# A change to a kernel

A Trainium2 kernel in raw Bass. Each change is traced through the code before it is run; then its result is given, and at the end why.

## The inputs

From the reference program:

~~~python
kernel_name = 'mk_xattn_seq_d2_seqx_r4_0f86f0'
~~~

The reference program's inputs, by name, type and shape:

~~~text
x: float32 [4, 512, 512]
ctx_2048: float32 [4, 64, 512]
mask_BxS2_bf1: bool [4, 64]
mask_BxS2_ik0: int32 [4, 64]
L0_xattn_ln1_w: float32 [512]
L0_xattn_ln1_b: float32 [512]
L0_xattn_q_w: float32 [512, 512]
L0_xattn_q_b: float32 [512]
L0_xattn_k_w: float32 [512, 512]
L0_xattn_k_b: float32 [512]
L0_xattn_v_w: float32 [512, 512]
L0_xattn_v_b: float32 [512]
L0_xattn_cproj_w: float32 [512, 512]
L0_xattn_cproj_b: float32 [512]
L0_xattn_ln2_w: float32 [512]
L0_xattn_ln2_b: float32 [512]
L0_xattn_fc_w: float32 [512, 2048]
L0_xattn_fc_b: float32 [2048]
L0_xattn_proj_w: float32 [2048, 512]
L0_xattn_proj_b: float32 [512]
L1_xattn_q_w: float32 [512, 512]
L1_xattn_q_b: float32 [512]
L1_xattn_kv_w: float32 [512, 1024]
L1_xattn_kv_b: float32 [1024]
L1_xattn_out_w: float32 [512, 512]
L1_xattn_out_b: float32 [512]
L1_xattn_postnorm_w: float32 [512]
L1_xattn_mlp_w1: float32 [512, 2048]
L1_xattn_mlp_b1: float32 [2048]
L1_xattn_mlp_w2: float32 [2048, 512]
L1_xattn_mlp_b2: float32 [512]
~~~

## The kernel

This version passes the check below. Parts that the changes do not touch are left out, as marked.

~~~python
from contextlib import ExitStack
import concourse.bass as bass
from concourse import mybir
F32 = mybir.dt.float32
F32R = mybir.dt.float32r
U8 = mybir.dt.uint8
I32 = mybir.dt.int32
ACT = mybir.ActivationFunctionType
ALU = mybir.AluOpType
AX_X = mybir.AxisListType.X
ds = bass.ds
P = 128
B, S, D = 4, 512, 512
C = 64
H, HD = 16, 32
INNER = 4 * D
KT = D // P
TT = S // P
HG = P // HD
G = H // HG
# ... lines 21 to 30 left out
ONE = 1
# ... lines 32 to 35 left out
        self.before = mlp_units
# ... lines 37 to 45 left out
EARLY = H - HG
# ... lines 47 to 81 left out
FIRST = ([f"nT{k}" for k in range(KT)] + ["nC", "nQ0", "nK0", "nKC0", "nQ1", "nK1", "nKC1"]
         + [f"nV{t}" for t in range(TT - 1)] + ["nR00"] + [f"nV{t}" for t in range(TT - 1, TT + 1)])
def first_max(t, part):
    at = 2 * t + part
    if t == TT - 1:
# ... lines 87 to 93 stand in the diff
    out = ["Q2"] + p(0) + ["Q3"] + n("T0") + p(1) + n("T1")
    out += n("T2") + p(2) + n("T3") + p(3) + n("Q0", "Q1")
    return out + ([f"O{t}" for t in range(TT)] if last else [])
FRONT, BODY, REAR = "front", "body", "rear"
UNITS0 = {FRONT: results0(True, False), BODY: results0(False, False), REAR: results0(False, True)}
USES0 = len(UNITS0[BODY])
BEGIN0 = {FRONT: len(FIRST0), BODY: len(FIRST0) + len(UNITS0[FRONT]) - USES0}
BEGIN0[REAR] = BEGIN0[BODY]
def use0(u, kind=None):
    return FIRST0.index(u) if kind is None else BEGIN0[kind] + UNITS0[kind].index(u)
def since(b, per, n):
    return b * per + ((max(n, 0) if isinstance(b, int) and b == 0 else n) + ONE)
# ... lines 106 to 108 left out
def use1(u, last=False, first=False):
    return FIRST.index(u) if first else len(FIRST) + BODIES1[last].index(u)
def split1(u, last=False, first=False):
# ... lines 112 to 127 left out
def at(base, b, per, n):
    return b * per + (base + max(n, 0) + ONE)
def program(nc, x, ctx, mask_bool, mask_int, w, x1, xm, x2, q_parts, k_parts, out):
    es = ExitStack()
    with es:
        def sb(name, shape, dt):
            return es.enter_context(nc.sbuf_tensor(name, shape, dt))
        started = []
        def sem(name):
            started.append(es.enter_context(nc.semaphore(name)))
            return started[-1]
        bank = [es.enter_context(nc.psum_tensor(f"bank{i}", [P, 512], F32)) for i in range(8)]
        W = sb("W", [P, 4, 2, KT, D], F32R)
        raw = sb("raw", [P, 2, D], F32)
        ident = sb("ident", [P, P], F32)
        cols = sb("cols", [P, 80], F32)
# ... lines 144 to 156 left out
        FA = sb("FA", [P, max(NF_ATT, NF_MLP)], F32)
# ... lines 158 to 164 left out
        nT = rows_[0:H // 2, :].rearrange("p (s a n) -> p s a n", s=2, a=2)
        zeros = rows_[H:H + 1, :].bitcast(F32)
        ones = rows_[33:34, :].bitcast(F32)
        pick = rows_[C:C + EARLY, :].bitcast(F32)
        pick_last = rows_[3 * HD:3 * HD + HG * TT, :].bitcast(F32)
# ... lines 170 to 175 left out
        VP = VP_.rearrange("p (t h n) -> p t h n", t=5, h=H)
# ... lines 177 to 194 left out
        xT0 = xT0_.rearrange("p (h k n) -> p h k n", h=2, k=KT)
# ... lines 196 to 202 left out
        hm_, mx_, sm_, rc_, tok0_, res0_, ex_, pn_, ct0_, wk_ = cut(FA, [
# ... lines 204 to 206 left out
        tok0 = tok0_.rearrange("p (t n) -> p t n", t=TT)
# ... lines 208 to 213 left out
        first_w = [t.rearrange("p (k n) -> p k n", k=KT) for t in (wk_, pn_, res0_, wk_)]
# ... lines 215 to 225 left out
        ident_ready = sem("ident_ready")
        par_loaded = sem("par_loaded")
        par_turned = sem("par_turned")
        consts = sem("consts")
# ... lines 230 to 264 left out
        raw_loaded = [es.enter_context(nc.semaphore(f"raw_loaded{i}")) for i in range(2)]
        w0_loaded = [sem(f"w0_loaded{i}") for i in range(4)]
        mask_loaded = sem("mask_loaded")
        zeroed = sem("zeroed")
        w0_hi = sem("w0_hi")
        w0_kv = sem("w0_kv")
        w0_qo = sem("w0_qo")
# ... lines 272 to 281 left out
        g_hi = sem("g_hi")
        g_lo = sem("g_lo")
# ... lines 284 to 299 stand in the diff
        mask2f = ex_[0:1, 576:576 + B * C]
        def tokens(t):
            return t.rearrange("b (t p) d -> p b t d", p=P)
        tok_loaded = sem("tok_loaded")
# ... lines 304 to 309 left out
        pb0_full = sem("pb0_full")
        pb0_free = sem("pb0_free")
# ... lines 312 to 317 stand in the diff
        q_hi_ready = sem("q_hi_ready")
        kh_ready = sem("kh_ready")
        kl_ready = sem("kl_ready")
        k_spread = sem("k_spread")
# ... lines 322 to 340 left out
        passed = sem("passed")
        def wait_apart(eng, *waits):
            for sem_, v in waits:
                eng.wait_ge(sem_, v)
            eng.sem_inc(passed, 1)
        block = es.enter_context(nc.Block())
        @block.sync
        def _(sp):
            def inputs0(nb):
                sp.dma_start(tok0, tokens(x)[:, ds(nb, 1), :, :]).then_inc(tok_loaded, 16)
            def weights0(i):
# ... lines 352 to 375 stand in the diff
            def tokens_ahead(L, q):
                sp.dma_start(raws[L.index][q], tokens((x1, x2)[L.index])[:, q // 2, (q % 2) * HALF:(q % 2 + 1) * HALF, :])\
                    .then_inc(nt_loaded[q % 4], 16)
            def attention0():
                src, dst = tokens(x), tokens(x1)
                def residual(b, t):
                    sp.dma_start(res0[:, t:t + 1, :], src[:, ds(b, 1), t:t + 1, :]).then_inc(res_loaded, 16)
                def store(b, t):
# ... lines 384 to 390 stand in the diff
                            sp.wait_ge(pb0_free, since(b, USES0, use0(f"pO{t}", kind) + 1))
# ... lines 392 to 394 left out
                        if kind == REAR and t == 0:
                            wait_apart(sp, (w0_qo, 2 * KT + ONE))
                            for q in range(4):
                                tokens_ahead(LAYERS[0], q)
                    if kind == REAR:
                        for t in range(TT):
                            sp.wait_ge(pb0_free, since(b, USES0, use0(f"O{t}", kind) + 1))
                            store(b, t)
                sp.dma_start(brow[:, :], w["cproj_b"].partition_broadcast(P)).then_inc(brow_loaded, 16)
                sp.wait_ge(w0_qo, KT + ONE)
# ... lines 405 to 408 left out
            def inputs1(nb):
                sp.dma_start(tok, tokens(xm)[:, ds(nb, 1), :, :]).then_inc(x_loaded, 16)
                sp.dma_start(ctok, ctx[ds(nb, 1), :, :].rearrange("o c d -> (o c) d")).then_inc(c_loaded, 16)
            def attention1():
                src, dst = tokens(xm), tokens(x2)
# ... lines 414 to 437 left out
                def batch(b, last):
# ... lines 439 to 451 left out
                    for c in range(G):
# ... lines 453 to 459 left out
                        turned = max_turns(c, last)
# ... lines 461 to 536 left out
            def mlp(L):
# ... lines 538 to 544 left out
                dst = tokens((xm, out)[L.index])
# ... lines 546 to 583 left out
                sp.wait_ge(layer_stored[b], 32 + ONE)
        @block.gpsimd
# ... lines 586 to 597 stand in the diff
            pool.memset(VB_[:, :].bitcast(F32), 0.0).then_inc(zeroed, 1)
            pool.wait_ge(zeroed, 4 + ONE)
            for j in range(HG):
                pool.memset(HM[j * HD:(j + 1) * HD, j:j + 1], 1.0).then_inc(zeroed, 1)
            pool.wait_ge(zeroed, 4 + HG + ONE)
# ... lines 603 to 612 left out
            def load(srcs, u, before):
                if u == 0:
                    pool.wait_ge(w_lo, before + ONE)
                    pool.dma_start(raw[:, 0, :], srcs[0]).then_inc(raw_loaded[0], 16)
                if u + 1 < len(srcs):
                    if before + u:
                        pool.wait_ge(w_lo, before + u + ONE)
                    pool.dma_start(raw[:, (u + 1) % 2, :], srcs[u + 1]).then_inc(raw_loaded[(u + 1) % 2], 16)
# ... lines 621 to 624 left out
            def rows(m, k, c0=0):
# ... lines 626 to 647 left out
            def mlp_group_weights(L, g):
# ... lines 649 to 652 left out
                if g == 0 and L.index == 0:
                    pool.wait_ge(pb0_full, since(B - 1, USES0, use0("Q3", REAR) + 1))
                elif g == 0:
                    pool.wait_ge(pb_full, at(0, B - 1, USES, use1("KC3", True) + 1))
                elif g == 1 and L.index == 0:
                    pool.wait_ge(pb0_full, since(B - 1, USES0, use0("O3", REAR) + 1))
# ... lines 659 to 663 left out
                for u in range(2 * KT):
                    load(srcs, u, before)
                    s, k = slot + u // KT, u % KT
                    split([(W[:, s, 0, k, :], W[:, s, 1, k, :])], [raw[:, u % 2, :]], u, before)
                    yield
            def mlp_weights(L, start):
                for g in range(start, NGRP):
                    for _ in mlp_group_weights(L, g):
# ... lines 672 to 682 stand in the diff
                                HM.unsqueeze(2).to_broadcast([P, HG, C]), ALU.mult)
                        last.then_inc(k_spread, 1)
                def probs(b, c):
                    for u in (2 * c, 2 * c + 1):
                        pool.wait_ge(s0_inv, since(b, 2 * G, u + 1))
                        wait_apart(pool, (pt_full, since(b, 2 * G, 2 * c - 2)))
                        pool.tensor_tensor(pn[:, u % 4, :].rearrange("p (m n) -> p m n", m=8),
                                           ex[:, u % 2, :].rearrange("p (m n) -> p m n", m=8),
                                           rc[:, u % 2, :].unsqueeze(2).to_broadcast([P, 8, C]),
                                           ALU.mult).then_inc(prob_ready, 1)
                def residual(b, ago):
                    pool.wait_ge(res_loaded, since(b, 16 * TT, 16 * TT * (1 - ago)))
                    for t in range(TT):
                        pool.tensor_tensor(res0[:, t, :], res0[:, t, :], brow[:, :], ALU.add).then_inc(res_biased, 1)
# ... lines 697 to 722 left out
            def attention1():
                def batch(b, last):
                    more = mlp_group_weights(LAYERS[1], 0) if last else None
                    for n in range(BSTEP):
                        m, r = C if STEPS[n % NSTEP][1] == TT else P, n % PRING
                        if lo_by_pool(n):
                            wait_apart(pool, (p_exp, at(0, b, BSTEP, n + 1)))
                            pool.tensor_tensor(pl[0:m, r, :], pf[0:m, r, :], ph[0:m, r, :].bitcast(F32),
                                               ALU.subtract).then_inc(p_lo_pool, 1)
                        elif not hi_by_act(n):
                            wait_apart(pool, (p_exp, at(0, b, BSTEP, n + 1)), (pv_step, at(0, b, BSTEP, n - PRING + 1)))
                            pool.tensor_scalar(ph[0:m, r, :], pf[0:m, r, :], 1.0, 0.0,
                                               ALU.mult, ALU.add).then_inc(p_hi, 1)
# ... lines 736 to 738 left out
                        if t >= 0 and at_t == 2:
                            wait_apart(pool, (xres_loaded, at(0, b, 16, 16)))
                            pool.tensor_tensor(tok[:, t, :], tok[:, t, :], brow[:, :], ALU.add).then_inc(xres_biased, 1)
                    if last:
                        for _ in more:
                            pass
                pool.wait_ge(brow_loaded, 16 * 3 + ONE)
# ... lines 746 to 757 stand in the diff
            attention1()
            mlp_weights(LAYERS[1], 1)
        @block.scalar
        def _(act):
            def sqrt_mlp(L, nb):
                wait_apart(act, (var_ready, at(base(L, 1), nb, 1, 1)))
                act.activation(sdev[:, :], mv[:, :, 1], ACT.Sqrt,
                               bias=cols[:, NPAR + L.index:NPAR + L.index + 1]).then_inc(sd_ready, 1)
# ... lines 766 to 779 left out
            def attention0():
                def sqrt(nb):
                    act.wait_ge(var0_ready, at(0, nb, 1, 1))
                    act.activation(sdev[:, :], mv[:, :, 1], ACT.Sqrt, bias=cols[:, NPAR:NPAR + 1])\
                        .then_inc(sd0_ready, 1)
                def full(b, u, kind=None):
                    n = use0(u, kind)
# ... lines 787 to 793 stand in the diff
                    act.activation(xT0[:, 0, k, :], src[:, :], ACT.Copy).then_inc(in_hi, 1)
                def context(i):
                    src = full(0, f"C{i}")
# ... lines 797 to 803 stand in the diff
                def values(b, kind):
                    act.wait_ge(v_full, b + 1 + ONE)
                    if kind != FRONT:
                        act.wait_ge(o0_full, since(b, G, 0))
                    for i in range(2):
                        for a in range(PAIRS):
                            rows, o = slice(i * C, (i + 1) * C), (2 * a + i) * HD
# ... lines 811 to 814 left out
                def q_hi(b, u, kind, of):
                    c = int(u[-1])
                    src = full(b, u, kind)
                    act.wait_ge(s0_full, since(of, 2 * G, 2 * c - 2))
                    act.activation(qg[:, c % 2, 0, :], src[:, :], ACT.Identity, bias=par("q_b", c))\
                        .then_inc(q_hi_ready, 1)
# ... lines 821 to 834 left out
                def batch(b, kind):
# ... lines 836 to 859 left out
                    if kind != FRONT:
                        act.wait_ge(pb0_full, since(b, USES0, use0("pO3", kind) + 1))
# ... lines 862 to 871 left out
                    if ahead:
                        q_hi(b, "nQ1", kind, b + 1)
                    else:
                        o_hi_(b, 3)
                        turned_mlp(LAYERS[0], 0, 2, 2)
                        turned_mlp(LAYERS[0], 0, 3, 3)
                def weights_hi(i):
# ... lines 879 to 901 stand in the diff
                    batch(b, BODY)
                batch(B - 1, REAR)
            def attention1():
                def full(b, u, last, first):
                    n = use1(u, last, first)
                    act.wait_ge(pb_full, at(0, b, USES, n + 1))
                    return bank[n % 2]
                def hi(b, u, last=False, first=False):
# ... lines 910 to 917 left out
                    if kind[0] == "T":
                        dst, src = xT[:, 0, int(kind[1:]), :], src[:, :]
                    elif kind == "C":
                        dst, src = cT[:, 0, :, :], src[:, 0:KT * C].rearrange("p (k n) -> p k n", k=KT)
                    elif kind[0] == "V":
# ... lines 923 to 926 left out
                        dst, src = VP[0:m, t, :, 0:HD], src[0:m, :].rearrange("p (h d) -> p h d", h=H)
# ... lines 928 to 1043 left out
            act.wait_ge(consts, 2 + ONE)
# ... lines 1045 to 1049 left out
        def _(dve):
            own = [0]
            def link(ins):
                own[0] += 1
                ins.then_inc(dve_own, 1)
                dve.wait_ge(dve_own, own[0] + ONE)
            def norm0(nb):
# ... lines 1057 to 1064 stand in the diff
                for t in range(TT):
                    last = dve.bn_aggr(mv[:, t, :], stats[:, t, :])
# ... lines 1067 to 1075 left out
            def norm_stats(L, nb):
# ... lines 1077 to 1088 left out
                else:
                    op.then_inc(normed, 1)
                    dve.wait_ge(normed, before + 2 + ONE)
                    dve.tensor_tensor(sdev[:, :], mv[:, :, 0], mv[:, :, 0], ALU.mult).then_inc(normed, 1)
                    dve.wait_ge(normed, before + 3 + ONE)
                    dve.tensor_tensor(mv[:, :, 1], mv[:, :, 1], sdev[:, :], ALU.add).then_inc(var_ready, 1)
# ... lines 1095 to 1097 left out
            def norm_apply(L, q):
# ... lines 1099 to 1101 left out
                for t in range(HALF):
                    i = HALF * (q % 2) + t
                    dst, src = halves[q][:, t, :], raws[L.index][q][:, t, :]
# ... lines 1105 to 1109 left out
            def turned_mlp(L, nb, u, b3=3):
                k, where = 2 * (u % 2), slice((u // 2) * HALF * P, (u // 2 + 1) * HALF * P)
                wait_apart(dve, (y_hi, at(base(L, 4), nb, 4, u + 1)))
                split_lo(yT[:, nb, 1, k:k + 2, where], bank[b3][:, :].rearrange("p (k n) -> p k n", k=2),
                         yT[:, nb, 0, k:k + 2, where], y_ready)
            def split_lo(dst, src, hi, sem_):
                dve.tensor_tensor(dst, src, hi.bitcast(F32), ALU.subtract).then_inc(sem_, 1)
            dve.memset(rows_[0:HD, :].bitcast(F32), 0.0)
            link(dve.memset(rows_[HD:2 * HD, :].bitcast(F32), 1.0))
            dve.memset(cols[:, NPAR:NPAR + 1], 1e-5).then_inc(consts, 1)
            dve.memset(cols[:, NPAR + 1:NPAR + 2], 1e-6).then_inc(consts, 1)
            dve.wait_ge(mask_loaded, 32 + ONE)
            link(dve.tensor_copy(maskf, maskr))
            link(dve.tensor_reduce(anyk[:, :], maskf.rearrange("p (b c) -> p b c", b=B), AX_X, ALU.max))
            link(dve.tensor_scalar(maskf[0:1, :], maskf[0:1, :], 1.0, BIG, ALU.subtract, ALU.mult))
            dve.tensor_copy(mask2f, mask2)
            link(dve.tensor_tensor(kbias[0:1, 0, :].rearrange("p (b c) -> p b c", b=B),
                                   maskf[0:1, :].rearrange("p (b c) -> p b c", b=B),
                                   anyk[0:1, :].unsqueeze(2).to_broadcast([1, B, C]), ALU.mult))
            link(dve.tensor_scalar(kbias[0:1, 1, :], mask2f, 0.0, -BIG, ALU.is_equal, ALU.mult))
            dve.tensor_scalar(anyk[:, :], anyk[:, :], float(SCALE0), None, ALU.mult)
# ... lines 1131 to 1147 stand in the diff
                    dve.wait_ge(c_hi, i + 1 + ONE)
# ... lines 1149 to 1164 stand in the diff
                        for a in range(PAIRS):
                            rows, o = slice(i * C, (i + 1) * C), (2 * a + i) * HD
                            last = dve.tensor_tensor(
                                VB[rows, 1, :, a, o:o + HD],
                                bank[6][0:C, :].rearrange("p (c n) -> p c n", c=G)[:, :, o:o + HD],
                                VB[rows, 0, :, a, o:o + HD].bitcast(F32), ALU.subtract)
                    last.then_inc(v_free, 1)
                def q_lo(of, u, kind=None):
                    c = int(u[-1])
                    dve.wait_ge(q_hi_ready, at(0, of, G, c + 1))
                    dve.scalar_tensor_tensor(out=qg[:, c % 2, 1, :], in0=bank[use0(u, kind) % 2][:, :],
                                             scalar=par("q_b", c), in1=qg[:, c % 2, 0, :].bitcast(F32),
                                             op0=ALU.add, op1=ALU.subtract).then_inc(pb0_free, 1)
                def less_max(b, c):
                    for u in (2 * c, 2 * c + 1):
                        s_ = bank[2 + u % 2][:, :].rearrange("p (m n) -> p m n", m=8)
                        dve.wait_ge(s0_full, since(b, 2 * G, u + 1))
                        dve.tensor_reduce(mx[:, u % 2, :], s_, AX_X, ALU.max).then_inc(s0_max, 1)
                        dve.wait_ge(s0_max, since(b, 2 * G, u + 1))
                        dve.wait_ge(prob_ready, since(b, 2 * G, u - 1))
                        dve.tensor_tensor(ex[:, u % 2, :].rearrange("p (m n) -> p m n", m=8), s_,
                                          mx[:, u % 2, :].unsqueeze(2).to_broadcast([P, 8, C]),
                                          ALU.subtract).then_inc(s0_less, 1)
                def inv_sum(b, c):
                    for u in (2 * c, 2 * c + 1):
                        dve.wait_ge(s0_exp, since(b, 2 * G, u + 1))
                        dve.tensor_reduce(sm[:, u % 2, :], ex[:, u % 2, :].rearrange("p (m n) -> p m n", m=8),
                                          AX_X, ALU.add).then_inc(s0_sum, 1)
                        dve.wait_ge(s0_sum, since(b, 2 * G, u + 1))
                        dve.reciprocal(rc[:, u % 2, :], sm[:, u % 2, :]).then_inc(s0_inv, 1)
# ... lines 1195 to 1209 left out
                def batch(b, kind):
# ... lines 1211 to 1264 left out
                    else:
                        o_lo_(b, 3)
                        turned_mlp(LAYERS[0], 0, 2, 2)
                        turned_mlp(LAYERS[0], 0, 3, 3)
                        for t in range(TT):
                            projected(b, t, f"O{t}", kind, 0)
                def weights_lo(i):
                    for k in range(KT):
                        dve.wait_ge(w0_hi, KT * (0, 2)[i] + k + 1 + ONE)
# ... lines 1274 to 1295 stand in the diff
                batch(B - 1, REAR)
            def attention1():
                def lo(b, u, last=False, first=False):
# ... lines 1299 to 1312 left out
                    elif kind[0] == "Q":
                        dve.scalar_tensor_tensor(out=qt[:, 1, :], in0=src[:, :], scalar=par("q_b1", int(kind[1:])),
                                                 in1=qt[:, 0, :].bitcast(F32), op0=ALU.add,
                                                 op1=ALU.subtract).then_inc(pb_free, 1)
                    else:
                        o, n = (S, C) if kind[1] == "C" else (0, S)
                        dve.scalar_tensor_tensor(out=kt[:, 1, o:o + n], in0=src[:, 0:n], scalar=par("k_b1", int(kind[-1])),
                                                 in1=kt[:, 0, o:o + n].bitcast(F32), op0=ALU.add,
                                                 op1=ALU.subtract).then_inc(pb_free, 1)
# ... lines 1322 to 1335 left out
                def batch(b, last):
# ... lines 1337 to 1350 left out
                    def inverse(q):
# ... lines 1352 to 1354 left out
                        part = s_early[:, q * P:(q + 1) * P]
# ... lines 1356 to 1463 left out
            def mlp(L):
                def batch(b, g, ahead):
# ... lines 1466 to 1499 left out
                    for t in range(TT):
# ... lines 1501 to 1504 left out
                        dve.tensor_tensor(a, bank[4 + t][:, :], a, ALU.add).then_inc(acc_added, 1)
# ... lines 1506 to 1513 left out
            mlp(LAYERS[1])
# ... lines 1515 to 1520 stand in the diff
                    wait_apart(pe, (normed, applied(L, 2 * nb + u // 2) + ONE))
# ... lines 1522 to 1529 left out
            def attention0():
                def free(b, u, kind=None):
                    n = use0(u, kind)
                    pe.wait_ge(pb0_free, since(b, USES0, n - 1))
                    return bank[n % 2]
# ... lines 1535 to 1544 stand in the diff
                    for k in range(KT):
                        last = pe.transpose(dst[:, k * P:(k + 1) * P], ctok0[:, i, k * P:(k + 1) * P], ident[:, :])
                    last.then_inc(pb0_full, 1)
# ... lines 1548 to 1554 stand in the diff
                                last = pe.matmul(dst[:, (c % 2) * B * C:(c % 2 + 1) * B * C],
# ... lines 1556 to 1562 stand in the diff
                        for a, d in HL:
                            last = pe.matmul(bank[6][0:C, :], cT0[:, a, k, b * C:(b + 1) * C], W[:, 2, d, k, :],
                                             start=(k == 0 and a == 0 and d == 0),
                                             stop=(k == KT - 1 and a == 1))
                    last.then_inc(v_full, 1)
# ... lines 1568 to 1575 stand in the diff
                            last = pe.matmul(dst[:, :], W[:, 0, a, k, c * P:(c + 1) * P], xT0[:, d, k, :],
                                             start=(k == 0 and a == 0 and d == 0),
                                             stop=(k == KT - 1 and a == 1))
# ... lines 1579 to 1586 stand in the diff
                            dst = bank[2 + u % 2][:, i * HG * C:(i + 1) * HG * C]
                            q = (2 * (u % 2) + i) * P
                            for a, d in HL:
                                pe.matmul(dst, qg[:, c % 2, a, q:q + P], KB[:, d, c, :],
# ... lines 1591 to 1614 left out
                def project(b, t, u, kind, ago):
                    if t == 0:
                        wait_apart(pe, (o0_lo, since(b, G, G - G * ago)))
                    dst = free(b, u, kind)
# ... lines 1619 to 1624 left out
                def batch(b, kind):
# ... lines 1626 to 1667 left out
                    if not ahead:
                        for u in (2, 3):
                            evacuated(LAYERS[0], 0, u - 1)
                            turn_mlp(LAYERS[0], 0, u, u)
                        for t in range(TT):
# ... lines 1673 to 1692 stand in the diff
                for b in range(1, B - 1):
                    batch(b, BODY)
                batch(B - 1, REAR)
            def attention1():
                U = LAYERS[1].before
                def free(b, u, last, first):
                    n = use1(u, last, first)
                    pe.wait_ge(pb_free, at(0, b, USES, n - 1))
                    return bank[n % 2]
                def project(b, u, part, parts, last=False, first=False):
# ... lines 1703 to 1705 left out
                    dst = free(b, u, last, first) if part == 0 else bank[n % 2]
# ... lines 1707 to 1751 left out
                def max_turn(b, u, nb, c, pair, last=False, first=False):
                    dst = free(b, u, last, first)
# ... lines 1754 to 1756 left out
                def batch(b, last):
# ... lines 1758 to 1779 left out
                    def output(t, ks):
                        dst = free(b, f"O{t}", last, False)
# ... lines 1782 to 1790 left out
                    def spread_inverse(k):
                        dst = free(b, f"B{k}", last, False)
# ... lines 1793 to 1801 left out
                    for c in range(G):
                        at_step = {s0 + part: (u, part, n) for s0, n, u in fillers(c, last) for part in range(n)}
                        turns = max_turns(c, last)
                        for i in range(NSTEP):
# ... lines 1806 to 1810 left out
                            if i in at_step:
                                u, part, n = at_step[i]
# ... lines 1813 to 1955 left out
~~~

## The check

Each version is built for the chip and then run in the instruction-level simulator with its race detector on. The run must end, and the outputs must be finite and agree with the reference within bounds. A version can fail by a data race, a semaphore race, a deadlock, NaN or inf, wrong values, a read of memory that it has not written, or a refusal by the build. The simulator fills memory that was never written with NaN and refuses most reads of bytes that still belong to an earlier tile.

## Change 1, to the kernel above

~~~diff
--- before.py
+++ after.py
@@ -87,7 +87,7 @@
         return range(10 + 3 * part, min(13 + 3 * part, NSTEP - SHIFT))
     return range((10 * at + 5) // 6, (10 * at + 15) // 6)
 BODIES1 = {False: results(False), True: results(True)}
-FIRST0 = ["C0", "C1", "T0", "K0", "T1", "K1", "T2", "T3", "Q0", "Q1"]
+FIRST0 = ["C0", "C1", "T0", "T1", "Q0", "Q1"]
 def results0(first, last):
     p = (lambda *ts: []) if first else (lambda *ts: [f"pO{t}" for t in ts])
     n = (lambda *us: []) if last else (lambda *us: [f"n{u}" for u in us])
@@ -284,16 +284,20 @@
         a_full = sem("a_full")
         acc_added = sem("acc_added")
         biased = sem("biased")
-        order = ["ln1_w", "ln1_b", "q_b", "v_b", "k_b", "ln2_w", "ln2_b", "fc_b",
-                 "q_b1", "k_b1", "v_b1", "post_w", "mlp_b1"]
+        order = ["ln1_w", "ln1_b", "q_b", "v_b", "k_b", "ln2_w", "ln2_b", "fc_b", "q_b1", "post_w", "mlp_b1"]
         col, at_row = {}, 0
         for name in order:
             col[name] = at_row
             at_row += (4 * D if name in ("fc_b", "mlp_b1") else D) // P
+        NROW = at_row
+        for name in ("k_b1", "v_b1"):
+            col[name] = at_row
+            at_row += D // P
         NPAR = at_row
         def par(name, k):
             return cols[:, col[name] + k:col[name] + k + 1]
-        par_rows = ex_[0:NPAR, 832:832 + P]
+        par_rows = ex_[0:NROW, 832:832 + P]
+        kv_rows = raw[0:G, 0, 0:2 * P].rearrange("p (n two) -> p two n", two=2)
         maskf = ex_[:, 0:B * C]
         maskr = ex_[:, 256:256 + B * C // 4].bitcast(U8)
         mask2 = ex_[0:1, 320:320 + B * C].bitcast(I32)
@@ -312,6 +316,11 @@
         y0_affine = sem("y0_affine")
         in_hi = sem("in_hi")
         c_hi = sem("c_hi")
+        tile_loaded = [sem(f"tile_loaded{t}") for t in range(TT)]
+        first_turned = sem("first_turned")
+        first_split = sem("first_split")
+        k_full = sem("k_full")
+        w0_q_hi = sem("w0_q_hi")
         v_full = sem("v_full")
         v_free = sem("v_free")
         v_hi = sem("v_hi")
@@ -352,24 +361,11 @@
                 sp.dma_start(first_w[i],
                              w[("k_w", "v_w", "q_w", "cproj_w")[i]].rearrange("(k p) n -> p k n", p=P))\
                     .then_inc(w0_loaded[i], 16)
-            sp.dma_start(maskr, mask_bool.rearrange("b c -> (b c)").partition_broadcast(P))\
-                .then_inc(mask_loaded, 16)
-            sp.dma_start(mask2, mask_int.rearrange("(o b) c -> o (b c)", o=1)).then_inc(mask_loaded, 16)
-            inputs0(0)
+            for t in range(TT):
+                sp.dma_start(tok0[:, t:t + 1, :], tokens(x)[:, 0:1, t:t + 1, :]).then_inc(tile_loaded[t], 16)
             sp.dma_start(ctok0, ctx.rearrange("(i b) c d -> (b c) i d", b=B // PAIRS)).then_inc(ctx_loaded, 16)
-            for name in order:
-                rows = (4 * D if name in ("fc_b", "mlp_b1") else D) // P
-                if name in ("k_b1", "v_b1"):
-                    two = w["kv_b"].rearrange("(c n two) -> two c n", n=P, two=2)
-                    with nc.allow_non_contiguous_dma(reason="kv_b interleaves k and v"):
-                        sp.dma_start(par_rows[col[name]:col[name] + rows, :],
-                                     two[int(name == "v_b1")]).then_inc(par_loaded, 16)
-                else:
-                    sp.dma_start(par_rows[col[name]:col[name] + rows, :],
-                                 w[name].rearrange("(c n) -> c n", n=P)).then_inc(par_loaded, 16)
-                if name == "ln2_b":
-                    weights0(0)
             weights0(2)
+            weights0(0)
             weights0(1)
             sp.wait_ge(w0_kv, KT + ONE)
             weights0(3)
@@ -384,7 +380,7 @@
                     sp.dma_start(dst[:, ds(b, 1), t:t + 1, :], res0[:, t:t + 1, :]).then_inc(stored, 16)
                 def batch(b, kind):
                     if kind != REAR:
-                        wait_apart(sp, (pb0_full, since(b, USES0, BEGIN0[kind] - 2)))
+                        wait_apart(sp, (pb0_full, since(b, USES0, BEGIN0[kind] - (1 if kind == FRONT else 2))))
                         inputs0(b + 1)
                     for t in range(TT):
                         if kind != FRONT:
@@ -586,12 +582,12 @@
         def _(pool):
             pool.sem_inc(ident_ready, ONE)
             pool.memset(ident[:], 0.0).then_inc(ident_ready, 1)
-            for sem_ in started:
-                if sem_ is not ident_ready:
-                    pool.sem_inc(sem_, ONE)
             pool.wait_ge(ident_ready, 1 + ONE)
             pool.affine_select(out=ident[:], in_=ident[:], compare_op=ALU.not_equal, fill=1.0,
                                base=0, pattern=[[-1, P]], channel_multiplier=1).then_inc(ident_ready, 1)
+            for sem_ in started[:len(started) // 2]:
+                if sem_ is not ident_ready:
+                    pool.sem_inc(sem_, ONE)
             pool.memset(KM_[:, :].bitcast(F32), 0.0).then_inc(zeroed, 1)
             pool.memset(HM, 0.0).then_inc(zeroed, 1)
             pool.memset(first_[:, :].bitcast(F32), 0.0).then_inc(zeroed, 1)
@@ -672,11 +668,12 @@
                         pass
             def attention0():
                 def spread(nb, b):
-                    pool.wait_ge(kl_ready, 1 + ONE)
                     if b is not None:
                         pool.wait_ge(s0_full, since(b, 2 * G, 2 * G))
-                    for h in range(2):
-                        for c in range(G):
+                    for c in range(G):
+                        if c % 2 == 0:
+                            pool.wait_ge(kl_ready, c // 2 + 1 + ONE)
+                        for h in range(2):
                             last = pool.tensor_tensor(
                                 KB[:, h, c, :].rearrange("p (j n) -> p j n", j=HG),
                                 kk[:, h, c, nb * C:(nb + 1) * C].bitcast(F32).unsqueeze(1).to_broadcast([P, HG, C]),
@@ -746,12 +743,21 @@
                 with pool.Fori(0, B - 1) as b:
                     batch(b, False)
                 batch(B - 1, True)
+            def weights_q():
+                pool.wait_ge(w0_loaded[2], 16 + ONE)
+                for k in range(KT):
+                    pool.tensor_scalar(W[:, 0, 0, k, :], first_w[2][:, k, :], 1.0, 0.0,
+                                       ALU.mult, ALU.add).then_inc(w0_q_hi, 1)
+                for k in range(KT):
+                    pool.wait_ge(w0_q_hi, k + 1 + ONE)
+                    pool.tensor_tensor(W[:, 0, 1, k, :], first_w[2][:, k, :],
+                                       W[:, 0, 0, k, :].bitcast(F32), ALU.subtract).then_inc(w0_qo, 1)
             def weights_lo(i):
                 for k in range(KT):
-                    pool.wait_ge(w0_hi, KT * (1, 3)[i] + k + 1 + ONE)
-                    pool.tensor_tensor(W[:, (0, 3)[i], 1, k, :], first_w[2 + i][:, k, :],
-                                       W[:, (0, 3)[i], 0, k, :].bitcast(F32), ALU.subtract).then_inc(w0_qo, 1)
-            weights_lo(0)
+                    pool.wait_ge(w0_hi, KT * 2 + k + 1 + ONE)
+                    pool.tensor_tensor(W[:, 3, 1, k, :], first_w[3][:, k, :],
+                                       W[:, 3, 0, k, :].bitcast(F32), ALU.subtract).then_inc(w0_qo, 1)
+            weights_q()
             attention0()
             mlp_weights(LAYERS[0], 1)
             attention_weights(LAYERS[1])
@@ -787,7 +793,11 @@
                     act.wait_ge(pb0_full, since(b, USES0, n + 1))
                     return bank[n % 2]
                 def turned(nb, b, k, kind=None):
-                    src = full(b, f"T{k}" if kind is None else f"nT{k}", kind)
+                    if kind is None and k > 1:
+                        act.wait_ge(first_turned, k - 1 + ONE)
+                        src = bank[k]
+                    else:
+                        src = full(b, f"T{k}" if kind is None else f"nT{k}", kind)
                     act.activation(src[:, :], src[:, :], ACT.Identity, bias=par("ln1_b", k),
                                    scale=par("ln1_w", k)).then_inc(y0_affine, 1)
                     act.wait_ge(y0_affine, at(0, nb, KT, k + 1))
@@ -797,7 +807,8 @@
                     act.activation(cT0[:, 0, :, i * P:(i + 1) * P], src[:, :].rearrange("p (k n) -> p k n", k=KT),
                                    ACT.Copy).then_inc(c_hi, 1)
                 def keys_hi(i):
-                    src = full(0, f"K{i}")
+                    act.wait_ge(k_full, i + 1 + ONE)
+                    src = bank[4 + i]
                     for c in (2 * i, 2 * i + 1):
                         act.activation(kk[:, 0, c, :], src[:, (c % 2) * B * C:(c % 2 + 1) * B * C], ACT.Identity,
                                        bias=par("k_b", c)).then_inc(kh_ready, 1)
@@ -879,23 +890,34 @@
                     act.wait_ge(w0_loaded[i], 16 + ONE)
                     for k in range(KT):
                         act.activation(W[:, (1, 2, 0, 3)[i], 0, k, :], first_w[i][:, k, :], ACT.Copy).then_inc(w0_hi, 1)
+                act.dma_start(maskr, mask_bool.rearrange("b c -> (b c)").partition_broadcast(P))\
+                    .then_inc(mask_loaded, 16)
+                act.dma_start(mask2, mask_int.rearrange("(o b) c -> o (b c)", o=1)).then_inc(mask_loaded, 16)
+                for name in order:
+                    rows = (4 * D if name in ("fc_b", "mlp_b1") else D) // P
+                    act.dma_start(par_rows[col[name]:col[name] + rows, :],
+                                  w[name].rearrange("(c n) -> c n", n=P)).then_inc(par_loaded, 16)
+                act.dma_start(kv_rows.rearrange("p two n -> p n two"),
+                              w["kv_b"].rearrange("(c n two) -> c n two", n=P, two=2)).then_inc(par_loaded, 16)
+                act.wait_ge(consts, 2 + ONE)
+                act.activation(cols[:, NPAR + 3:NPAR + 4], cols[:, NPAR:NPAR + 1], ACT.Sqrt)
+                sqrt(0)
                 context(0)
                 context(1)
-                sqrt(0)
-                weights_hi(0)
                 act.wait_ge(consts, 3 + ONE)
                 turned(0, 0, 0)
-                keys_hi(0)
                 turned(0, 0, 1)
-                keys_hi(1)
-                weights_hi(2)
+                weights_hi(0)
                 turned(0, 0, 2)
                 turned(0, 0, 3)
+                act.activation(cols[:, NPAR + 3:NPAR + 4], cols[:, NPAR:NPAR + 1], ACT.Exp)
+                keys_hi(0)
                 q_hi(0, "Q0", None, 0)
-                q_hi(0, "Q1", None, 0)
                 weights_hi(1)
+                keys_hi(1)
                 act.wait_ge(zeroed, 4 + ONE)
                 exp(0, 0)
+                q_hi(0, "Q1", None, 0)
                 weights_hi(3)
                 batch(0, FRONT)
                 for b in range(1, B - 1):
@@ -1057,8 +1079,11 @@
                 norm0_stats(nb)
                 norm0_apply(nb)
             def norm0_stats(nb):
-                dve.wait_ge(tok_loaded, at(0, nb, 16, 16))
+                if nb:
+                    dve.wait_ge(tok_loaded, at(0, nb - 1, 16, 16))
                 for t in range(TT):
+                    if nb == 0:
+                        dve.wait_ge(tile_loaded[t], 16 + ONE)
                     last = dve.bn_stats(stats[:, t, :], tok0[:, t, :])
                 last.then_inc(tok_normed, 1)
                 wait_apart(dve, (tok_normed, at(0, nb, 3, 1)))
@@ -1131,17 +1156,21 @@
             norm0(0)
             dve.wait_ge(par_turned, 1 + ONE)
             link(dve.tensor_copy(cols[:, 0:NPAR], bank[7][:, 0:NPAR]))
-            dve.wait_ge(ident_ready, 2 + ONE)
-            dve.tensor_copy(pick.rearrange("p (h n) -> p h n", h=H),
-                            ident[C:C + EARLY, C:C + H].unsqueeze(2).to_broadcast([EARLY, H, HD]))
-            corner = slice(3 * HD, 3 * HD + HG * TT)
-            link(dve.tensor_copy(pick_last.rearrange("p (t j n) -> p t j n", t=TT, j=HG),
-                                 ident[corner, corner].rearrange("p (j t) -> p t j", t=TT)
-                                 .unsqueeze(3).to_broadcast([HG * TT, TT, HG, HD])))
             dve.memset(cols[:, NPAR + 2:NPAR + 3], 0.0).then_inc(consts, 1)
+            def picks():
+                dve.wait_ge(ident_ready, 2 + ONE)
+                dve.tensor_copy(pick.rearrange("p (h n) -> p h n", h=H),
+                                ident[C:C + EARLY, C:C + H].unsqueeze(2).to_broadcast([EARLY, H, HD]))
+                corner = slice(3 * HD, 3 * HD + HG * TT)
+                link(dve.tensor_copy(pick_last.rearrange("p (t j n) -> p t j n", t=TT, j=HG),
+                                     ident[corner, corner].rearrange("p (j t) -> p t j", t=TT)
+                                     .unsqueeze(3).to_broadcast([HG * TT, TT, HG, HD])))
             def attention0():
                 def turned(nb, k, u, kind=None):
                     dve.wait_ge(in_hi, at(0, nb, KT, k + 1))
+                    if kind is None and k > 1:
+                        split_lo(xT0[:, 1, k, :], bank[k][:, :], xT0[:, 0, k, :], first_split)
+                        return
                     split_lo(xT0[:, 1, k, :], bank[use0(u, kind) % 2][:, :], xT0[:, 0, k, :], pb0_free)
                 def context(i):
                     part = slice(i * P, (i + 1) * P)
@@ -1149,16 +1178,13 @@
                     split_lo(cT0[:, 1, :, part], bank[use0(f"C{i}") % 2][:, :].rearrange("p (k n) -> p k n", k=KT),
                              cT0[:, 0, :, part], pb0_free)
                 def keys(i):
-                    src = bank[use0(f"K{i}") % 2]
+                    src = bank[4 + i]
                     dve.wait_ge(kh_ready, 2 * i + 2 + ONE)
                     for c in (2 * i, 2 * i + 1):
                         last = dve.scalar_tensor_tensor(
                             out=kk[:, 1, c, :], in0=src[:, (c % 2) * B * C:(c % 2 + 1) * B * C],
                             scalar=par("k_b", c), in1=kk[:, 0, c, :].bitcast(F32), op0=ALU.add, op1=ALU.subtract)
-                    last.then_inc(pb0_free, 1)
-                    if i == 1:
-                        dve.wait_ge(pb0_free, use0("K1") + 1 + ONE)
-                        dve.sem_inc(kl_ready, 1)
+                    last.then_inc(kl_ready, 1)
                 def values(b, kind):
                     dve.wait_ge(v_hi, at(0, b, 1, 1))
                     for i in range(2):
@@ -1274,22 +1300,23 @@
                         split_lo(W[:, 1 + i, 1, k, :], first_w[i][:, k, :], W[:, 1 + i, 0, k, :], w0_kv)
                 context(0)
                 context(1)
-                weights_lo(0)
+                picks()
+                turned(0, 0, "T0")
                 dve.wait_ge(zeroed, 5 + HG + ONE)
                 dve.tensor_copy(KM_[0:1, :].rearrange("p (b j n) -> p b j n", b=B, j=HG),
                                 kbias[0:1, 0, :].bitcast(F32).rearrange("p (b n) -> p b n", b=B)
                                 .unsqueeze(2).to_broadcast([1, B, HG, C])).then_inc(consts, 1)
-                turned(0, 0, "T0")
-                keys(0)
                 turned(0, 1, "T1")
-                keys(1)
+                weights_lo(0)
                 turned(0, 2, "T2")
                 turned(0, 3, "T3")
+                keys(0)
                 q_lo(0, "Q0")
+                keys(1)
+                less_max(0, 0)
                 q_lo(0, "Q1")
+                inv_sum(0, 0)
                 weights_lo(1)
-                less_max(0, 0)
-                inv_sum(0, 0)
                 batch(0, FRONT)
                 for b in range(1, B - 1):
                     batch(b, BODY)
@@ -1515,6 +1542,10 @@
         @block.tensor
         def _(pe):
             HL = ((0, 0), (0, 1), (1, 0))
+            for sem_ in reversed(started[len(started) // 2:]):
+                if sem_ is not ident_ready:
+                    pe.sem_inc(sem_, ONE)
+            pe.wait_ge(ident_ready, 2 + ONE)
             pe.wait_ge(ident_ready, 2 + ONE)
             def turn_mlp(L, nb, u, b3=3):
                 if u % 2 == 0:
@@ -1535,10 +1566,11 @@
                 def turn_tokens(nb, b, k, u, kind=None):
                     if k == 0:
                         wait_apart(pe, (tok_normed, at(0, nb, 3, 3)))
-                    dst = free(b, u, kind)
+                    apart = kind is None and k > 1
+                    dst = bank[k] if apart else free(b, u, kind)
                     for t in range(TT):
                         last = pe.transpose(dst[:, t * P:(t + 1) * P], tok0[:, t, k * P:(k + 1) * P], ident[:, :])
-                    last.then_inc(pb0_full, 1)
+                    last.then_inc(first_turned if apart else pb0_full, 1)
                 def context(i):
                     pe.wait_ge(ctx_loaded, 16 + ONE)
                     dst = free(0, f"C{i}")
@@ -1548,7 +1580,7 @@
                 def keys(i):
                     if i == 0:
                         wait_apart(pe, (pb0_free, use0("C1") + 1 + ONE))
-                    dst = free(0, f"K{i}")
+                    dst = bank[4 + i]
                     for c in (2 * i, 2 * i + 1):
                         for k in range(KT):
                             for a, d in HL:
@@ -1556,7 +1588,7 @@
                                                  W[:, 1, a, k, c * P:(c + 1) * P], cT0[:, d, k, :],
                                                  start=(k == 0 and a == 0 and d == 0),
                                                  stop=(k == KT - 1 and a == 1))
-                    last.then_inc(pb0_full, 1)
+                    last.then_inc(k_full, 1)
                 def values(b, kind):
                     pe.wait_ge(o0_lo, since(b, G, -1))
                     for k in range(KT):
@@ -1568,8 +1600,10 @@
                 def q_proj(b, u, kind=None):
                     c = int(u[-1])
                     if c == 0:
-                        t3 = "T3" if kind is None else "nT3"
-                        wait_apart(pe, (pb0_free, since(b, USES0, use0(t3, kind) + 1)))
+                        if kind is None:
+                            wait_apart(pe, (pb0_free, use0("T1") + 1 + ONE), (first_split, 2 + ONE))
+                        else:
+                            wait_apart(pe, (pb0_free, since(b, USES0, use0("nT3", kind) + 1)))
                     dst = free(b, u, kind)
                     for k in range(KT):
                         for a, d in HL:
@@ -1579,8 +1613,7 @@
                     last.then_inc(pb0_full, 1)
                 def scores(b, c, q_done):
                     wait_apart(pe, (pb0_free, q_done))
-                    if c == 0:
-                        wait_apart(pe, (k_spread, at(0, b, 2, 2)))
+                    wait_apart(pe, (k_spread, at(0, b, G, c + 1)))
                     for u in (2 * c, 2 * c + 1):
                         pe.wait_ge(s0_less, since(b, 2 * G, u - 1))
                         for i in range(2):
@@ -1673,20 +1706,21 @@
                             project(b, t, f"O{t}", kind, 0)
                 context(0)
                 context(1)
-                pe.wait_ge(par_loaded, 16 * len(order) + ONE)
-                pe.transpose(bank[7][:, 0:NPAR], par_rows, ident[0:NPAR, 0:NPAR]).then_inc(par_turned, 1)
-                turn_tokens(0, 0, 0, "T0")
+                pe.wait_ge(par_loaded, 16 * (len(order) + 1) + ONE)
+                pe.transpose(bank[7][:, 0:NROW], par_rows, ident[0:NROW, 0:NROW])
+                for i in range(2):
+                    last = pe.transpose(bank[7][:, NROW + G * i:NROW + G * (i + 1)], kv_rows[:, i, :], ident[0:G, 0:G])
+                last.then_inc(par_turned, 1)
+                for k in range(KT):
+                    turn_tokens(0, 0, k, f"T{k}")
                 pe.wait_ge(w0_kv, KT + ONE)
                 keys(0)
-                turn_tokens(0, 0, 1, "T1")
-                keys(1)
-                turn_tokens(0, 0, 2, "T2")
-                turn_tokens(0, 0, 3, "T3")
                 pe.wait_ge(w0_qo, KT + ONE)
                 q_proj(0, "Q0")
-                q_proj(0, "Q1")
+                keys(1)
                 pe.wait_ge(consts, 4 + ONE)
                 scores(0, 0, use0("Q0") + 1 + ONE)
+                q_proj(0, "Q1")
                 pe.wait_ge(w0_kv, 2 * KT + ONE)
                 batch(0, FRONT)
                 pe.wait_ge(w0_qo, 2 * KT + ONE)
~~~

### Trace

1. The diff in order.
- `FIRST0` shrinks from 10 units to 6: C0, C1, T0, T1, Q0, Q1.
- `order` loses `k_b1` and `v_b1`, which get columns after `NROW`. `kv_rows` lies in `raw`.
- New semaphores: `tile_loaded[0..3]`, `first_turned`, `first_split`, `k_full`, `w0_q_hi`.
- SP loads tok0 tile by tile. The mask and parameter DMAs move to ACT. The weight load order becomes 2, 0, 1, then 3.
- The SP gate in `FRONT` becomes `BEGIN0 - 1`.
- Pool adds ONE to the first half of `started` after `affine_select`, and PE adds it to the other half.
- `spread` is c-major, with four `k_spread` increments per batch. `weights_q` is new on Pool.
- ACT and DVE take T2 and T3 from banks 2 and 3, and K0 and K1 from banks 4 and 5. The start-up order changes on every engine, with DVE `weights_lo(1)` now after `inv_sum(0, 0)`.
- PE changes to match, and bank 7 is filled by three transposes.

2. Counts of the rotating banks. `use0` gives C0=0, C1=1, T0=2, T1=3, Q0=4, Q1=5, so the banks are 0,1,0,1,0,1. PE increments `pb0_full` in that order. T2 and T3 use `first_turned` and the keys use `k_full`. DVE increments `pb0_free` for C0, C1, T0, T1, Q0, Q1. `q_proj` waits for `pb0_free` >= 3+1+1 = 5 and `first_split` >= 3, which covers T1, T2 and T3. The parity of `BEGIN0` is kept (10 to 6). The counts agree.

3. Are banks 2 and 3 free for the scores? `scores(0, 0, use0("Q0") + 1 + ONE)` waits for `pb0_free` >= 6, the increment of DVE's `q_lo(0, "Q0")`. In DVE order that follows `turned` for T2 and T3, each of which waited for ACT's `in_hi`. The earlier readers are finished. Keys in banks 4 and 5, values in bank 6 and parameters in bank 7 stay apart.

4. The token reload. `inputs0(1)` waits for `pb0_full` >= 5+1, so Q0 is full. PE issues Q0 after T3, so tok0 has been read. For nb=1, `norm0_stats` waits for `at(0, 0, 16, 16)` = 17, the first `tok_loaded` DMA plus ONE. For nb=0 each tile waits for 17 on its own semaphore.

5. Parameters. Nine names of 4 rows and two of 16 give NROW = 68, and NPAR = 76. The scratch column is 79 in an 80-column `cols`, within bounds. `par_loaded` gets 11+1 DMAs, and PE waits for 16*12+ONE. The kv transposes write columns 68..71 and 72..75, so the copy of 0..75 reads only written data. `raw` is next loaded for the MLP behind `pb0_full` of the last batch, long after the transpose of `kv_rows`.

6. `spread`: at `c == 0` Pool needs `kl_ready` >= 2, at `c == 2` it needs 3. DVE's `keys(0)` and `keys(1)` give one each. `last.then_inc(k_spread, 1)` now sits inside `for c`, giving 4 per batch, and PE waits for 4b+c+2. At b=0, c=0 that is 2; at b=3, c=3 it is 17. They match.

7. Can the start-up hang? PE reaches T3 without a weight, then needs `w0_kv` 4+ONE. DVE gives it after ACT's `weights_hi(0)`, which follows T0 and T1. Q0 needs `w0_qo` from Pool's `weights_q`, which waits only for its own DMA. PE's `keys(1)` precedes the scores, ACT's `keys_hi(1)` precedes `exp(0, 0)`, and DVE's `keys(1)` precedes `less_max`. PE's Q1 follows the scores, whose `s0_less` targets are 0. No cycle shows.

8. `w0_hi`. ACT now runs `weights_hi` for 0, 1, 3, so v is increments 5..8 and cproj 9..12. DVE's unchanged line is `dve.wait_ge(w0_hi, KT * (0, 2)[i] + k + 1 + ONE)`, and for i=1 it asks for increments 9..12, those of cproj. Does that hang? ACT's `weights_hi(3)` comes after `q_hi(0, "Q1")` and needs `w0_loaded[3]`, which SP issues after `w0_kv` 4+ONE. Both arrive without DVE's `weights_lo(1)`. It is a late wait and still implies that v's high part is written. Its effect is that DVE reads `first_w[1]` much later than before.

9. Who else touches `first_w[1]`? The line `first_w = [... for t in (wk_, pn_, res0_, wk_)]` puts v_w in `pn_`. It is 4*512 elements, the buffer of the probabilities `pn[:, u % 4, :]`. The view line for `pn` is left out, but the names come from one `cut`. Pool's `probs(0, 0)` writes `pn[:, 0, :]` and `pn[:, 1, :]` after `s0_inv` >= 1+ONE and 2+ONE, and after `pt_full` at `since(0, 8, -2)`, which is only ONE. So `s0_inv` is the one printed order against the start-up.

10. The old DVE order was `weights_lo(1)`, `less_max(0, 0)`, `inv_sum(0, 0)`, so `s0_inv` implied that v_w had been read. The new order is `inv_sum(0, 0)`, then `weights_lo(1)`. `dve.reciprocal(...).then_inc(s0_inv, 1)` releases Pool while DVE has yet to run `split_lo(W[:, 2, 1, k, :], first_w[1][:, k, :], ...)` for k=0..3. ACT's reads of `first_w[1]` precede `exp(0, 0)` and are ordered, but the DVE reads are not. PE's wait for `w0_kv` 2*KT sits on PE and precedes the PV work, so it does not hold Pool's first probs. Should Pool run its own `weights_lo(1)` first, that waits for `w0_hi` from ACT, which says nothing of these DVE reads.

11. By step 8, DVE waits for `weights_hi(3)` before its first read, so Pool's write probably comes first. v's low part would then be computed from probabilities. Lines 697 to 722 of Pool's batch are left out; an unseen wait there, such as one for `w0_kv` 2*KT, could close this, and the earlier order gave no need of one.

12. Remaining places. `res0_` holds q_w, read by Pool before `w0_qo`; PE's Q0 waits for that and SP's `FRONT` gate waits for Q0. The split of the ONE increments leaves the first half unordered with `ident_ready`. DVE's wait for `zeroed` before `weights_lo(0)` orders that half for `w0_hi`. ACT's `consts` wait precedes `sqrt(0)`, on which DVE's third `consts` increment depends. A semaphore race stays possible but is not shown.

13. Weighing. The banks, counts and waits of the new start-up close. The move of `weights_lo(1)` behind `inv_sum(0, 0)` does not: Pool's write of `pn` and DVE's read of `first_w[1]` share bytes with no printed order. Wrong values would follow, but the race detector should meet the overlap first. The forecast is a data race in SBUF.

Verdict before the run: it fails with a data race (chance of passing: 14 in 100).

### Result

The version failed with a semaphore race.

~~~text
SemaphoreRace: Pool (I-925) waits for semaphore $203 w0_q_hi >= 2, which can be met by PE (I-7516) (incremented it to 1), Pool (I-920) (incremented it to 2) and also by Pool (I-920) (incremented it to 2), Pool (I-921) (incremented it to 3), Pool (I-922) (incremented it to 4), Pool (I-923) (incremented it to 5): on hardware the wait may pass after either.
~~~

## Trying a fix

The message concerns Pool's wait for `w0_q_hi` >= 2. PE gives `w0_q_hi` its `ONE` (I-7516), and `weights_q` issues four increments (I-920 to I-923) before its first wait for `w0_q_hi`. Nothing printed orders PE's increment before them, so the value 2 means either `ONE` plus I-920, or I-920 plus I-921. The split of `started` set this off; before it, Pool gave every `ONE`. A repair needs a count that only one set of increments can reach. `KT + ONE` = 5 is the total, so one wait before the subtractions suffices and the split can stay. The other printed early waits checked are exact totals or follow an ordering with the engine that gives `ONE`. Separately, steps 8 to 11 already found that DVE reads `first_w[1]` after releasing `s0_inv`, behind a stale count for `w0_hi`. `weights_lo(1)` must precede `inv_sum(0, 0)` and count the second group.

~~~diff
--- before.py
+++ after.py
@@ -749,6 +749,6 @@
                     pool.tensor_scalar(W[:, 0, 0, k, :], first_w[2][:, k, :], 1.0, 0.0,
                                        ALU.mult, ALU.add).then_inc(w0_q_hi, 1)
+                pool.wait_ge(w0_q_hi, KT + ONE)
                 for k in range(KT):
-                    pool.wait_ge(w0_q_hi, k + 1 + ONE)
                     pool.tensor_tensor(W[:, 0, 1, k, :], first_w[2][:, k, :],
                                        W[:, 0, 0, k, :].bitcast(F32), ALU.subtract).then_inc(w0_qo, 1)
@@ -1297,5 +1297,5 @@
                 def weights_lo(i):
                     for k in range(KT):
-                        dve.wait_ge(w0_hi, KT * (0, 2)[i] + k + 1 + ONE)
+                        dve.wait_ge(w0_hi, KT * i + k + 1 + ONE)
                         split_lo(W[:, 1 + i, 1, k, :], first_w[i][:, k, :], W[:, 1 + i, 0, k, :], w0_kv)
                 context(0)
@@ -1316,6 +1316,6 @@
                 less_max(0, 0)
                 q_lo(0, "Q1")
+                weights_lo(1)
                 inv_sum(0, 0)
-                weights_lo(1)
                 batch(0, FRONT)
                 for b in range(1, B - 1):
~~~

Five is every increment `w0_q_hi` ever receives, so the wait cannot pass without PE's `ONE`, and PE gives that unconditionally. The DVE move restores the reads of `first_w[1]` before `s0_inv`; ACT's `weights_hi(1)` does not depend on `s0_inv`, so no cycle appears. The main risk is another semaphore whose `ONE` is now unordered, perhaps in left-out lines, or an overlap in the rearranged start-up. The printed orders support a pass. Chance of passing: 66 in 100.

The patched version passed the check.

The run confirms that the patched version clears the check; it was not run on a chip. A total count was not the only repair: by the rule below, an order that puts PE's `ONE` before Pool's four increments, or Pool giving that `ONE` itself, would also remove the second set. The wait for 5 cures the reported race and keeps the split, but gives up any overlap of the first subtraction with later `tensor_scalar` work. Moving `weights_lo(1)` takes back one reordering of the change. No run tested that move or the `w0_hi` count alone, and the overlap in `pn_` that they answer rests partly on left-out lines.

## Why change 1 failed

For a wait for at least a count, an increment that the wait did not count is safe when it is ordered after the wait, or after the increments that the wait counted. For the wait for 2, the counted ones are PE's ONE and I-920. I-921 to I-923 stand before the wait, and nothing orders them after PE's ONE, so they can take its place in the count. In the passing kernel Pool added every ONE itself, in program order before its own later increments, and `w0_q_hi` did not exist.

By the code's arithmetic, a wait for k+2 needs at least k+1 Pool increments whether ONE is early or late, and a missing ONE only delays it. So for this pair only the checker objects, although the message says that on hardware the wait may pass after either. The chip's behaviour was not run.

The trace in hindsight. Step 12 went wrong. It touched the split of the ONE increments, looked only at the first half, and left it with "A semaphore race stays possible but is not shown". It never asked which engine adds the ONE of each new semaphore. Step 7 treated `weights_q` as closed because it "waits only for its own DMA"; its own `w0_q_hi` waits were never counted. That semaphore is declared late, which points to PE's half, and four increments stand before the first wait for it. Step 12's remark that a `zeroed` wait on DVE orders Pool's half gives no order for PE's half.

Step 13 repeats the miss: "The banks, counts and waits of the new start-up close" is false for the waits for `w0_q_hi`, and the forecast of a data race named the wrong kind of failure. Step 7 also gives the first `s0_less` targets as 0. `since` yields ONE, which is 1.

The race of steps 9 to 11, DVE's late read of `first_w[1]` against Pool's write of `pn`, is likely on the printed lines but was never reported, as the first check stopped earlier. The patched version puts the read before `inv_sum(0, 0)` again, so its pass neither proves nor refutes that race.

To carry over. When start-up increments are split between engines, take each wait and the increments that it does not count, and check that each of these is ordered after the wait or after all that it counted, the starting value included unless the wait follows an ordering with the engine that gives it. Where neither holds, order the starting value first or wait for the full total. Do so even when a late starting value can only delay the wait.
